# A change to a kernel

A Trainium2 kernel in raw Bass. Each change is traced through the code before it is run; then its result is given, and at the end why.

## The inputs

The reference program's inputs, by name, type and shape:

~~~text
L0_attn_x: float32 [4, 512, 128]
L0_attn_wq: float32 [128, 128]
L0_attn_wk: float32 [128, 128]
L0_attn_wv: float32 [128, 128]
L0_attn_wo: float32 [128, 128]
L0_ffn_wqkv: float32 [2, 128, 1536]
L0_ffn_q_scale: float32 [2, 64]
L0_ffn_k_scale: float32 [2, 64]
L0_ffn_wo: float32 [2, 512, 128]
L0_ffn_ln_g: float32 [2, 128]
L0_ffn_ln_b: float32 [2, 128]
L0_ffn_w1: float32 [2, 128, 682]
L0_ffn_b1: float32 [2, 682]
L0_ffn_w2: float32 [2, 341, 128]
L0_ffn_b2: float32 [2, 128]
L1_attn_w_qkv: float32 [128, 6144]
L1_attn_w_out: float32 [1024, 128]
L1_ffn_router_w: float32 [128, 8]
L1_ffn_router_b: float32 [8]
L1_ffn_W1: float32 [8, 128, 512]
L1_ffn_b1: float32 [8, 512]
L1_ffn_W2: float32 [8, 512, 128]
L1_ffn_b2: float32 [8, 128]
L2_attn_time_mix_k: float32 [1, 1, 128]
L2_attn_time_mix_v: float32 [1, 1, 128]
L2_attn_time_mix_r: float32 [1, 1, 128]
L2_attn_time_decay: float32 [128]
L2_attn_time_first: float32 [128]
L2_attn_Wk: float32 [128, 128]
L2_attn_Wv: float32 [128, 128]
L2_attn_Wr: float32 [128, 128]
L2_attn_Wo: float32 [128, 128]
L2_ffn_Wr: float32 [8, 128]
L2_ffn_Wqkv: float32 [8, 128, 384]
L2_ffn_Wo: float32 [8, 128, 128]
L3_attn_norm_w: float32 [128]
L3_attn_norm_b: float32 [128]
L3_attn_W_in: float32 [256, 128]
L3_attn_b_in: float32 [256]
L3_attn_A: float32 [256, 16]
L3_attn_B_ssm: float32 [256, 16]
L3_attn_C_ssm: float32 [256, 16]
L3_attn_W_out: float32 [128, 256]
L3_attn_b_out: float32 [128]
L3_ffn_gate_w: float32 [64, 128]
L3_ffn_w_gate: float32 [64, 96, 128]
L3_ffn_w_up: float32 [64, 96, 128]
L3_ffn_w_down: float32 [64, 128, 96]
~~~

## The kernel

This version passes the check below. Parts that the changes do not touch are left out, as marked.

~~~python
from contextlib import ExitStack
import concourse.bass as bass
from concourse import mybir
from concourse.alu_op_type import AluOpType as ALU
ACT = mybir.ActivationFunctionType
AX = mybir.AxisListType.X
F32 = mybir.dt.float32
BF16 = mybir.dt.bfloat16
U32 = mybir.dt.uint32
P = 128
B, S, D = 4, 512, 128
TB = S // P
# ... lines 13 to 1005 left out
        after = core.cf[:, C_AFTER:C_AFTER + P].unsqueeze(1).to_broadcast([P, TB, P])
# ... lines 1007 to 1150 left out
                        for u in range(NU):
                            project(b, h + 2, u + 1)
                            turn_probs(b, h, u)
                        look_scores(b, h + 2)
                        if h == 0:
                            pe.wait_ge(added, b + 1)
                        weigh_values(b, h)
                        if h == TURN_AT:
                            turn(pe, core, ln, b + 1, xn, psP, turned)
                    pe.wait_ge(y_ready, b + 1)
                    for t in range(TB):
                        last = pe.transpose(psO[:, t * P:(t + 1) * P], yT[:, t * P:(t + 1) * P], core.ident)
                    last.then_inc(y_turned, 1)
            @block.vector
            def _(dve):
                def mask_look(b, h):
                    dve.wait_ge(look_tanh, b * H + h + 1)
                    dve.scalar_tensor_tensor(out=look[:, :].rearrange("p (t i) -> p t i", t=TB),
                                             in0=th_look[:, :].rearrange("p (t i) -> p t i", t=TB), scalar=1.0,
                                             in1=after, op0=ALU.add, op1=ALU.mult).then_inc(look_ready, 1)
                def lowering(b, h):
                    dve.wait_ge(sum_tanh, b * H + h + 1)
                    dve.scalar_tensor_tensor(out=lower[:, h % 2, :], in0=th_sum[:, :], scalar=1.0, in1=psD[:, :],
                                             op0=ALU.add, op1=ALU.mult).then_inc(lower_ready, 1)
                ln.vector(dve, 0, lambda t: core.X[:, t, :], lambda t: xn[:, t, :])
                mask_look(0, 0)
                lowering(0, 0)
                mask_look(0, 1)
                dve.wait_ge(xt_ready, 1)
                dve.tensor_copy(xT[:, :], xT_next[:, :]).then_inc(xt_moved, 1)
                dve.memset(inv[:, :], 0.0).then_inc(added, 1)
                dve.wait_ge(added, 1)
                with dve.Fori(0, B) as b:
                    def next_tokens(t):
                        return core.X[:, b * TB + TB + t, :]
                    for h in range(H):
                        c = Chain(dve, vec, b * (H * VEC) + h * VEC)
                        if h == LN_AT:
                            ln.statistics(dve, b + 1, next_tokens)
                        if h == LN_AT + 1:
                            ln.finish(dve, b + 1, next_tokens, lambda t: xn[:, t, :])
                        lowering(b, h + 1)
                        dve.wait_ge(lower_ready, b * H + h + 1)
                        for u in range(NU + 1):
                            if u < NU:
                                dve.wait_ge(scores_done, (b * H + h) * NU + u + 1)
                                for i, at in UNITS[u]:
                                    diag = psS[:, u, at + i * P:at + (i + 1) * P]
                                    c(dve.scalar_tensor_tensor(out=diag, in0=lower[:, h % 2, i * P:(i + 1) * P],
                                                               scalar=-0.5, in1=diag, op0=ALU.mult, op1=ALU.add))
                                c.wait()
                                for i, at in UNITS[u]:
                                    last = dve.tensor_reduce(neg_max[:, i:i + 1], psS[:, u, at:at + (i + 1) * P],
                                                             AX, ALU.max, negate=True)
                                last.then_inc(max_ready, 1)
                            if u >= 1:
                                dve.wait_ge(probs_ready, (b * H + h) * NU + u)
                                for i, at in UNITS[u - 1]:
                                    c(dve.reciprocal(inv[:, i:i + 1], sums[:, i:i + 1]))
                                c.wait()
                                for i, at in UNITS[u - 1]:
                                    row = probs[:, u - 1, at:at + (i + 1) * P]
                                    last = dve.tensor_scalar(row, row, inv[:, i:i + 1], None, ALU.mult)
                                last.then_inc(normed, 1)
                        assert c.n == VEC, c.n
                        mask_look(b, h + 2)
                    dve.tensor_copy(xT[:, :], xT_next[:, :]).then_inc(xt_moved, 1)
                    dve.wait_ge(y_turned, b + 1)
                    add_to_stream(dve, core, b, psO[:, :], added)
                    dve.wait_ge(added, b + 2)
def layer0_ffn(nc, core):
    DEPTH, H, DH, WIN = 2, 8, 64, 64
    HALF = D // 2
    HID = 341
    CH = (HID + P - 1) // P
    last_rows = HID - (CH - 1) * P
    K = WIN + P
    QK_SCALE = 8.0
    NU = TB * 2
    HU = H // 2
# ... lines 1231 to 1237 stand in the diff
        def sem(name):
            return core.semaphore(ctx, "L0f_" + name)
        ln = LayerNorm(nc, ctx, "L0f_ln", core)
        w = core.w["L0f"]
        x = sb("x", [P, TB, D])
        h = sb("h", [P, TB, D])
        hT = sb("hT", [P, S])
        table = sb("table", [P, DEPTH, 2, 2, TB * DH])
        scratch = sb("scratch", [P, 2 * HU * K])
        squares = scratch[:, 0:2 * S].rearrange("p (j n) -> p j n", j=2)
        norms = sb("norms", [P, 2, TB, H])
        root = sb("root", [P, 2, TB, H])
        guess = sb("guess", [P, 2, TB, H])
        corr = sb("corr", [P, 2, TB, H])
        inv_norm = sb("inv_norm", [P, 2, TB, H])
        qk = sb("qk", [P, 2, TB, S])
        part = sb("part", [P, 2, S])
        qkT = sb("qkT", [P, 2, HU, S])
        v = sb("v", [P, TB, S])
        v_before = sb("v_before", [WIN, TB, S])
        neg_max = sb("neg_max", [P, TB, H])
        bias = sb("bias", [P, TB, H])
        sums = sb("sums", [P, TB, H])
        inv = sb("inv", [P, TB, H])
        probs = scratch[:, :].rearrange("p (j g k) -> p j g k", j=2, g=HU)
        own_T = qk[:, 1, 0:2, :]
        before_T = qk[0:WIN, 1, 2:4, :]
        o = part[:, 0, :]
        oT = part[:, 1, :]
        gelu = qk[:, 0, 0:CH, :]
        gated = qk[:, 1, 0:CH, :]
        psS = ctx.enter_context(nc.psum_tensor("L0f_psS", [P, 4, S], F32))
        psP = ctx.enter_context(nc.psum_tensor("L0f_psP", [P, 2, S], F32))
        psO = ctx.enter_context(nc.psum_tensor("L0f_psO", [P, S], F32))
        psX = ctx.enter_context(nc.psum_tensor("L0f_psX", [P, S], F32))
        (tables, shifted, half_ready, h_ready, turned, ht_ready, qk_done, squared, vec, v_done, v_ready, squares_used,
         rotated, before_loaded, norms_ready, rooted, inv_ready, k_scaled, q_late, qk_ready,
         qk_turned, qkt_ready, scores_done, bias_ready, probs_ready, own_turned, before_turned,
         own_ready, before_ready, av_done, o_ready, o_turned, ot_ready, y_done, x_ready, a_done, g_done, gelu_ready,
         gated_ready, out_done, added) = (sem(n) for n in (
             "tables shifted half_ready h_ready turned ht_ready qk_done squared vec v_done v_ready squares_used "
             "rotated before_loaded norms_ready rooted inv_ready k_scaled q_late qk_ready "
             "qk_turned qkt_ready scores_done bias_ready probs_ready own_turned before_turned "
             "own_ready before_ready av_done o_ready o_turned ot_ready y_done x_ready a_done g_done gelu_ready "
             "gated_ready out_done added").split())
        VEC = 2 * 20
        shift_in = core.cf[:, C_SHIFT:C_SHIFT + P]
        shift_over = core.cf[:, C_OVER:C_OVER + P]
        def rows(c):
            return P if c < CH - 1 else last_rows
        def halves(ap):
            return ap.rearrange("p (h a d) -> p h a d", h=H, a=2)
        def first_key(t):
            return WIN if t == 0 else 0
        def scores_of(n):
            return psS[:, 2 * (n % 2):2 * (n % 2) + 2, 0:2 * K].rearrange("p b (g k) -> p b g k", g=2)
        with nc.Block() as block:
            @block.sync
            def _(sp):
                load_layer1_weights(core, sp)
                for bl in range(B * DEPTH):
                    sp.wait_ge(v_ready, bl * TB + TB)
                    sp.dma_start(v_before[:, 1:TB, :], v[WIN:P, 0:TB - 1, :]).then_inc(before_loaded, 16)
                    sp.wait_ge(before_loaded, bl * 16 + 16)
            @block.gpsimd
            def _(pool):
                with pool.Fori(0, B * DEPTH) as bl:
                    def add_swapped(n):
                        j, t = KINDS[n]
                        pool.wait_ge(rotated, bl * NQK + n + 1)
                        pool.tensor_tensor(qk[:, j, t, :], qk[:, j, t, :], part[:, n % 2, :],
                                           ALU.add).then_inc(qk_ready, 1)
                    for n in range(TB):
                        add_swapped(n)
                    for t in range(TB):
                        k = qk[:, 1, t, :].rearrange("p (h d) -> p h d", h=H)
                        pool.wait_ge(qk_ready, bl * NPOOL + t + 1)
                        pool.wait_ge(inv_ready, bl * 2 + 1)
                        pool.tensor_tensor(k, k, inv_norm[:, 1, t, :].unsqueeze(2).to_broadcast([P, H, DH]),
                                           ALU.mult).then_inc(k_scaled, 1)
                        if TB + t < NPOOL:
                            add_swapped(TB + t)
            @block.scalar
            def _(act):
# ... lines 1322 to 1329 left out
                with act.Fori(0, B) as b:
                    ln.scalar(act, b * 3)
                    for l in range(DEPTH):
# ... lines 1333 to 1336 left out
                        for n in range(NQK):
                            act.wait_ge(qk_done, bl * NQK + n + 1)
                            if 2 <= n < TB + 2:
                                act.wait_ge(squares_used, bl * TB + n - 1)
                            if n >= TB + 2:
                                act.wait_ge(squared, bl * NQK + n - 1)
# ... lines 1343 to 1355 left out
                        for m in range(NQK):
                            if m == NQK // 2:
                                roots(bl, 0)
                            t = m // 2
                            act.wait_ge(qk_turned, bl * NQK + m + 1)
# ... lines 1361 to 1400 left out
            def _(pe):
# ... lines 1402 to 1464 left out
                with pe.Fori(0, B) as b:
                    for l in range(DEPTH):
# ... lines 1467 to 1478 left out
                        for n in range(NQK):
                            j, t = KINDS[n]
                            if n >= 4:
                                pe.wait_ge(rotated, bl * NQK + n - 3)
                                pe.wait_ge(squared, bl * NQK + n - 3)
# ... lines 1484 to 1491 left out
                        for m in range(NQK):
                            t = m // 2
                            if m % 2:
                                if TB + t < NPOOL:
                                    pe.wait_ge(qk_ready, bl * NPOOL + TB + t + 1)
                                else:
                                    pe.wait_ge(q_late, bl * (NQK - NPOOL) + TB + t - NPOOL + 1)
                                if t >= 1:
                                    pe.wait_ge(qkt_ready, bl * NQK + m - 1)
                            else:
                                pe.wait_ge(k_scaled, bl * TB + t + 1)
                                if t >= 2:
                                    pe.wait_ge(qkt_ready, bl * NQK + m - 3)
                            for g in range(HU):
                                ps = psX[:, g * P:(g + 1) * P] if m % 2 else psP[:, t % 2, g * P:(g + 1) * P]
                                last = pe.transpose(ps, qk[:, 1 - m % 2, t, g * P:(g + 1) * P], core.ident)
                            last.then_inc(qk_turned, 1)
                        pe.wait_ge(qkt_ready, bl * 8 + 8)
                        for n in range(NU + 4):
                            if n < NU:
                                scores(bl, n)
                            if 0 <= n - 1 < NU:
                                turn_probs(bl, n - 1)
                            if 0 <= n - 2 < NU:
                                weigh_values(bl, n - 2)
                            if n - 3 >= 0 and (n - 3) % 2 and n - 3 < NU:
                                turn_out(bl, (n - 3) // 2)
                            if n - 4 >= 0 and (n - 4) % 2:
                                project_out(bl, l, (n - 4) // 2)
                        pe.wait_ge(x_ready, bl * (TB + 1) + TB)
                        shift(0, b)
                        for t in range(TB):
                            pe.wait_ge(ln.ready, b * (3 * TB) + (l + 1) * TB + t + 1)
                            last = pe.transpose(psX[:, t * P:(t + 1) * P], h[:, t, :], core.ident)
                        last.then_inc(turned, 1)
                        pe.wait_ge(ht_ready, bl * 2 + 2)
                        for c in range(CH):
                            ps = psS[:, 3, :] if c == 0 else psP[:, c - 1, :]
                            pe.matmul(ps[0:rows(c), :], w["w1"][:, l, HID + c * P:HID + c * P + rows(c)], hT[:, :],
                                      start=True, stop=True).then_inc(g_done, 1)
                            pe.matmul(psS[0:rows(c), c, :], w["w1"][:, l, c * P:c * P + rows(c)], hT[:, :],
                                      start=True, stop=True).then_inc(a_done, 1)
                        pe.wait_ge(gated_ready, bl * CH + CH)
                        for t in range(TB):
                            out = psO[:, t * P:(t + 1) * P]
                            for c in range(CH):
                                pe.matmul(out, gated[0:rows(c), c, t * P:(t + 1) * P], w["w2"][0:rows(c), l, c, :],
                                          start=c == 0, stop=False)
                            last = pe.matmul(out, core.ones_row, w["b2"][0:1, l, :], start=False, stop=True)
                        last.then_inc(out_done, 1)
            @block.vector
            def _(dve):
                core.wait_weights(dve, "L0f")
                for l in range(DEPTH):
                    for j in range(2):
                        for f in range(2):
                            last = dve.tensor_tensor(
                                table[:, l, j, f, :].rearrange("p (t d) -> p t d", t=TB),
                                w["pos"][:, j, f, :].rearrange("p (t d) -> p t d", t=TB),
                                w["scales"][:, l * 4 + j * 2 + f, :].unsqueeze(1).to_broadcast([P, TB, DH]), ALU.mult)
                last.then_inc(tables, 1)
                dve.wait_ge(tables, 1)
                def inverse(c, bl, j):
                    scale = 1.0 if j else QK_SCALE
                    dve.wait_ge(rooted, bl * 2 + (1 - j) + 1)
                    c(dve.reciprocal(guess[:, j, :, :], root[:, j, :, :]))
                    c.wait()
                    c(dve.tensor_tensor(corr[:, j, :, :], guess[:, j, :, :], guess[:, j, :, :], ALU.mult))
                    c.wait()
                    c(dve.tensor_tensor(corr[:, j, :, :], corr[:, j, :, :], norms[:, j, :, :], ALU.mult))
                    c.wait()
                    c(dve.tensor_scalar(corr[:, j, :, :], corr[:, j, :, :], -0.5 * scale, 1.5 * scale,
                                        ALU.mult, ALU.add))
                    c.wait()
                    dve.tensor_tensor(inv_norm[:, j, :, :], corr[:, j, :, :], guess[:, j, :, :],
                                      ALU.mult).then_inc(inv_ready, 1)
                with dve.Fori(0, B) as b:
                    ln.vector(dve, b * 3, lambda t: core.X[:, b * TB + t, :], lambda t: x[:, t, :])
                    c = Chain(dve, vec, b * VEC)
                    for l in range(DEPTH):
                        bl = b * DEPTH + l
                        if l == 0:
                            dve.wait_ge(ln.ready, b * (3 * TB) + TB)
                        dve.tensor_copy(h[:, :, 0:HALF], x[:, :, 0:HALF]).then_inc(h_ready, 1)
                        for n in range(NQK):
                            j, t = KINDS[n]
                            ps = psS[:, n % 4, :]
                            cos = table[:, l, j, 0, t * DH:(t + 1) * DH].unsqueeze(1).to_broadcast([P, H, DH])
                            sin = table[:, l, j, 1, t * DH:(t + 1) * DH].rearrange("p (a d) -> p a d", a=2)
                            dve.wait_ge(squared, bl * NQK + n + 1)
                            if n < TB:
                                dve.tensor_reduce(norms[:, j, t, :],
                                                  squares[:, n % 2, :].rearrange("p (h d) -> p h d", h=H),
                                                  AX, ALU.add).then_inc(squares_used, 1)
                            dve.tensor_tensor(qk[:, j, t, :].rearrange("p (h d) -> p h d", h=H),
                                              ps.rearrange("p (h d) -> p h d", h=H), cos, ALU.mult)
                            if n >= 2:
                                dve.wait_ge(qk_ready, bl * NPOOL + n - 1)
                            for a in range(2):
                                last = dve.tensor_tensor(halves(part[:, n % 2, :])[:, :, a, :],
                                                         halves(ps)[:, :, 1 - a, :],
                                                         sin[:, a, :].unsqueeze(1).to_broadcast([P, H, DH // 2]),
                                                         ALU.mult)
                            last.then_inc(rotated, 1)
                            if n >= NPOOL:
                                dve.wait_ge(rotated, bl * NQK + n + 1)
                                dve.tensor_tensor(qk[:, j, t, :], qk[:, j, t, :], part[:, n % 2, :],
                                                  ALU.add).then_inc(q_late, 1)
                            if t == TB - 1:
                                if n < TB:
                                    dve.wait_ge(squares_used, bl * TB + n + 1)
                                dve.tensor_scalar(norms[:, j, :, :], norms[:, j, :, :], 1e-24, None,
                                                  ALU.max).then_inc(norms_ready, 1)
                            if n == TB:
                                inverse(c, bl, 1)
                        inverse(c, bl, 0)
                        dve.wait_ge(inv_ready, bl * 2 + 2)
                        for n in range(NU + 4):
                            if n < NU:
                                t, half = n // 2, n % 2
                                hs = slice(half * HU, half * HU + HU)
                                dve.wait_ge(scores_done, bl * NU + n + 1)
                                c(dve.tensor_reduce(neg_max[:, t, hs].rearrange("p (g b) -> p b g", b=2),
                                                    scores_of(n)[:, :, :, first_key(t):K], AX, ALU.max, negate=True))
                                c.wait()
                                dve.tensor_tensor(bias[:, t, hs], neg_max[:, t, hs], inv_norm[:, 0, t, hs],
                                                  ALU.mult).then_inc(bias_ready, 1)
                            m = n - 1
                            if 0 <= m < NU:
                                dve.wait_ge(own_turned, bl * NU + m + 1)
                                if m >= 2:
                                    dve.wait_ge(av_done, bl * NU + m - 1)
                                dve.tensor_copy(own_T[:, m % 2, :], psP[:, 0, :]).then_inc(own_ready, 1)
                            m = n - 2
                            if m >= 0 and m % 2 and m < NU:
                                t = m // 2
                                dve.wait_ge(av_done, bl * NU + m + 1)
                                dve.wait_ge(probs_ready, bl * NU + m + 1)
                                if t >= 1:
                                    dve.wait_ge(o_turned, bl * TB + t)
                                c(dve.reciprocal(inv[:, t, :], sums[:, t, :]))
                                c.wait()
                                dve.tensor_tensor(o.rearrange("p (h d) -> p h d", h=H),
                                                  psO[:, :].rearrange("p (h d) -> p h d", h=H),
                                                  inv[:, t, :].unsqueeze(2).to_broadcast([P, H, DH]),
                                                  ALU.mult).then_inc(o_ready, 1)
                            m = n - 4
                            if m >= 0 and m % 2:
                                t = m // 2
                                dve.wait_ge(y_done, bl * TB + t + 1)
                                dve.tensor_tensor(x[:, t, :], x[:, t, :], psX[:, 0:D], ALU.add).then_inc(x_ready, 1)
                        dve.wait_ge(x_ready, bl * (TB + 1) + TB)
                        dve.tensor_copy(h[:, :, 0:HALF], x[:, :, 0:HALF]).then_inc(h_ready, 1)
                        dve.wait_ge(h_ready, bl * 2 + 2)
                        dve.wait_ge(half_ready, bl * 2 + 2)
                        ln.vector(dve, b * 3 + 1 + l, lambda t: h[:, t, :], lambda t: h[:, t, :])
                        for k in range(CH):
                            r = rows(k)
                            dve.wait_ge(gelu_ready, bl * CH + k + 1)
                            dve.wait_ge(a_done, bl * CH + k + 1)
                            dve.scalar_tensor_tensor(out=gated[0:r, k, :], in0=psS[0:r, k, :],
                                                     scalar=w["b1"][0:r, l * 2 * CH + k:l * 2 * CH + k + 1],
                                                     in1=gelu[0:r, k, :], op0=ALU.add,
                                                     op1=ALU.mult).then_inc(gated_ready, 1)
                        dve.wait_ge(out_done, bl + 1)
                        dve.tensor_tensor(x[:, :, :], x[:, :, :], psO[:, :].rearrange("p (t d) -> p t d", t=TB),
                                          ALU.add).then_inc(x_ready, 1)
                        dve.wait_ge(x_ready, bl * (TB + 1) + TB + 1)
                    xb = core.X[:, bass.ds(b * TB, TB), :]
                    dve.tensor_tensor(xb, xb, x[:, :, :], ALU.add).then_inc(added, 1)
                    dve.wait_ge(added, b + 1)
                    assert c.n == VEC, c.n
def layer2_ffn(nc, core):
    E, TOPK = 8, 64
    PAIRS = E // 2
    ROT = 32
    SCALE = float(D) ** -0.5
    G = D + 2 * ROT
    BP = P // B
    TOP = 23
    with ExitStack() as ctx:
# ... lines 1673 to 2473 left out
~~~

## The check

Each version is built for the chip and then run in the instruction-level simulator with its race detector on. The run must end, and the outputs must be finite and agree with the reference within bounds. A version can fail by a data race, a semaphore race, a deadlock, NaN or inf, wrong values, a read of memory that it has not written, or a refusal by the build. The simulator fills memory that was never written with NaN and refuses most reads of bytes that still belong to an earlier tile.

## Change 1, to the kernel above

~~~diff
--- before.py
+++ after.py
@@ -1231,7 +1231,7 @@
     NB = NU - 2
     KINDS = [(1, t) for t in range(TB)] + [(0, t) for t in range(TB)]
     NQK = len(KINDS)
-    NPOOL = NQK - 2
+    NPOOL = NQK - 4
     with ExitStack() as ctx:
         def sb(name, shape, dt=F32):
             return ctx.enter_context(nc.sbuf_tensor("L0f_" + name, shape, dt))
~~~

### Trace

1. The diff has one hunk: `NPOOL = NQK - 2` becomes `NPOOL = NQK - 4`. `KINDS` holds TB = 4 entries (1, t) followed by 4 entries (0, t), so `NQK` = 8 and `NPOOL` goes from 6 to 4. No shape, bank or buffer size changes. The constant feeds the GpSimd adds, the base of each `qk_ready` count, the `q_late` counts, the VectorE branch `if n >= NPOOL`, and the PE wait choice `if TB + t < NPOOL`.

2. GpSimd increments of `qk_ready`. `for n in range(TB): add_swapped(n)` gives four increments per `bl`. The later call is guarded by `if TB + t < NPOOL`. With 6 it ran for t = 0 and 1, giving 6 in total, which agreed with the old base `bl * NPOOL`. With 4, `4 + t < 4` never holds, so there are 4 per trip. The base `bl * 4` agrees with that. The wait for `k`, `bl * NPOOL + t + 1`, peaks at `bl*4 + 4`, which closes at the fourth add.

3. PE waits. For odd m, `TB + t < NPOOL` is never true, so every q tile takes `q_late` at `bl * (NQK - NPOOL) + TB + t - NPOOL + 1`, which is `bl*4 + t + 1`. VectorE must therefore increment `q_late` for n = 4, 5, 6 and 7. Its branch `if n >= NPOOL` now covers exactly those four, so the number of increments agrees.

4. New VectorE adds at n = 4 and 5. Is `part` read before it is complete? The add follows `dve.wait_ge(rotated, bl * NQK + n + 1)`, and `rotated` is attached to the second `part` write of the same n. The earlier cosine product into `qk[:, 0, t, :]` precedes those on the same engine. The Trainium skill gives VectorE a strict FIFO queue, and warns that a same-engine read after write needs a semaphore; this wait supplies one on the last producer. Both operands are in SBUF and start at partition 0, so the operands are legal.

5. Reuse of `part[:, n % 2, :]`. The guard is
`if n >= 2: dve.wait_ge(qk_ready, bl * NPOOL + n - 1)`.
It requires GpSimd to have finished add n - 2. For bl = 0 the targets are: n = 2 needs 1, n = 3 needs 2, n = 4 needs 3, n = 5 needs 4, n = 6 needs 5, n = 7 needs 6. In the old version 6 increments existed, so the last target was just met. Now GpSimd supplies 4.

6. Can `qk_ready` reach 5 during bl = 0 by any other route? The fifth increment would be `add_swapped(0)` of bl = 1. That first executes `pool.wait_ge(rotated, bl * NQK + n + 1)`, with value 9. `rotated` is incremented by VectorE once per n, after the guard. Before n = 6 it stands at 6 (n = 0 to 5). VectorE waits for `qk_ready` 5, and GpSimd needs `rotated` 9, which only VectorE's later instructions raise. The cycle is closed. The old counts balance at 6 per trip from GpSimd alone, so a further incrementer in the ScalarE or PE lines left out would have upset the base `bl * NPOOL` in the passing version. The VectorE adds increment `q_late`, not `qk_ready`.

7. Is n = 6 reached? At n = 4, `inverse(c, bl, 1)` waits for `rooted` 1, whose producer is ScalarE in lines left out. Its input `norms_ready` is raised at n = 3, before the wait, as in the old version. GpSimd needs `inv_ready` 1 only for scaling k, after its first four adds, so the targets for n = 2 to 5 are met without it. PE projection waits at n = 7 need `rotated` and `squared` 4, already within reach. VectorE thus arrives at n = 6 and stops there.

8. What the other engines do then. PE takes `q_late` 1 and 2 from n = 4 and 5, and its m = 5 transpose needs `q_late` 3, produced only after the blocked guard. ScalarE's `qk_turned` count stalls behind PE. No engine can release VectorE.

9. Does another fault come earlier? The adds at n = 4 and 5 replace GpSimd adds, with the ordering from step 4. The n = 4 and n = 5 overwrites of `part` still wait for GpSimd adds 2 and 3 (targets 3 and 4). No unordered access shows in the printed lines ahead of the stall.

10. Weighing: the reuse guard still counts GpSimd adds for tiles that have moved to VectorE. On every schedule, the first trip of the layer-0 feed-forward block stops at n = 6, waiting for `qk_ready` 5 when at most 4 can come. The forecast is a deadlock.

Verdict before the run: it deadlocks (chance of passing: 2 in 100).

### Result

The version deadlocked.

~~~text
DeadlockException: Deadlock detected!
simulate(): machine quiescent with 22 timeline(s) still parked — deadlock:
  core 0 I-4489: parked on SemWait { wait: SyncWait { sync_type: semaphore, id: 146, ant_name: Some("L0f_v_ready"), wait_mode: sem_ge_imm, wait_value: Some(8), wait_reg: None }, receive_overhead_ns: 0 }
  core 0 I-4521: parked on SemWait { wait: SyncWait { sync_type: semaphore, id: 148, ant_name: Some("L0f_rotated"), wait_mode: sem_ge_reg, wait_value: None, wait_reg: Some("Pool_tmp_4518") }, receive_overhead_ns: 35 }
  core 0 I-4691: parked on SemWait { wait: SyncWait { sync_type: semaphore, id: 150, ant_name: Some("L0f_norms_ready"), wait_mode: sem_ge_reg, wait_value: None, wait_reg: Some("Activation_tmp_4688") }, receive_overhead_ns: 8 }
[cut]
~~~

## Trying a fix

Steps 5 and 6 found it: the `part` guard wants `qk_ready` 5 at n = 6, and GpSimd supplies 4. Pool parked on `L0f_rotated` agrees; the VectorE line is cut. Tiles moved to VectorE must be counted by `q_late`; the PE waits already choose so.

~~~diff
--- before.py
+++ after.py
@@ -1586,6 +1586,8 @@
                             dve.tensor_tensor(qk[:, j, t, :].rearrange("p (h d) -> p h d", h=H),
                                               ps.rearrange("p (h d) -> p h d", h=H), cos, ALU.mult)
-                            if n >= 2:
+                            if 2 <= n < NPOOL + 2:
                                 dve.wait_ge(qk_ready, bl * NPOOL + n - 1)
+                            if n >= NPOOL + 2:
+                                dve.wait_ge(q_late, bl * (NQK - NPOOL) + n - NPOOL - 1)
                             for a in range(2):
                                 last = dve.tensor_tensor(halves(part[:, n % 2, :])[:, :, a, :],
~~~

For n = 2 to 5 the guard still asks `qk_ready` for 1 to 4. For n = 6 and 7 it asks `q_late` for `bl * 4 + 1` and `bl * 4 + 2`, raised by VectorE's own adds at n = 4 and 5, which come earlier in its queue. Each wait thus closes and covers the last read of that `part` half. The remaining risk is a left-out line that relied on GpSimd's two later adds, which seems small. Chance of passing: 93 in 100.

The patched version passed the check.

The run confirms the one hunk: the guard now waits for the engine that performs each add, and the patch cures the fault. It was not run on a chip. All of the change stays, with tiles 4 to 7 added by VectorE, and the guard's `qk_ready` waits at n = 6 and 7 become `q_late` waits. Whether the new `q_late` waits on VectorE's own adds are needed for order was not tested. No other printed wait needs mending.

## Why change 1 failed

The deciding rule is the code's semaphore arithmetic: a wait for at least a count can be met only if enough increments can come before it, and the guard counted adds that had moved to an engine that increments another semaphore.

In the kernel above, `NPOOL` = 6 protected the guard: the largest tile it waits for is 7 - 2 = 5, which GpSimd added. A chip would hang too, since the same wait can never be met (not run).

The trace in hindsight. The forecast of the trace was right, and steps 5 and 6 decided it.

Step 8 is false in "ScalarE's `qk_turned` count stalls behind PE". The message parks ScalarE on `L0f_norms_ready`. At m = 4, `roots(bl, 0)` comes before the `qk_turned` wait for 5, and PE can raise `qk_turned` to 5 (m = 0 to 4), since it blocks only at m = 5 on `q_late` 3. The body of `roots` is left out, so that call is the likely source.

Step 6 inferred from the old balance that the left-out lines hold no other incrementer. The deadlock supports this. Step 7 rested on left-out lines for `rooted`. The patched version ran to the end, which supports its account that those waits can be met.

To carry over. When a constant moves work from one engine to another, check every wait that counts that work, buffer-reuse guards included, and confirm for each moved piece of work that the awaited semaphore is incremented by the engine that now does it.
